# A change to a kernel

A Trainium2 kernel in raw Bass. Each change is traced through the code before it is run; then its result is given, and at the end why.

## The inputs

From the reference program:

~~~python
kernel_name = 'mk_gnn_preln_d2_gnn_r32_f0a046'
~~~

The reference program's inputs, by name, type and shape:

~~~text
x: float32 [3125, 128]
src: int32 [53125]
dst: int32 [53125]
L0_gnn_enc_w1: float32 [128, 128]
L0_gnn_enc_b1: float32 [128]
L0_gnn_enc_w2: float32 [128, 128]
L0_gnn_enc_b2: float32 [128]
L0_gnn_conv_w: float32 [5, 128, 128]
L0_gnn_gru_wih: float32 [384, 128]
L0_gnn_gru_whh: float32 [384, 128]
L0_gnn_gru_bih: float32 [384]
L0_gnn_gru_bhh: float32 [384]
L0_gnn_dec_w1: float32 [128, 128]
L0_gnn_dec_b1: float32 [128]
L0_gnn_dec_w2: float32 [128, 128]
L0_gnn_dec_b2: float32 [128]
L1_gnn_W1: float32 [256, 128]
L1_gnn_b1: float32 [256]
L1_gnn_W2: float32 [128, 256]
L1_gnn_b2: float32 [128]
~~~

## The kernel

This version passes the check below. Parts that the changes do not touch are left out, as marked.

~~~python
import concourse.bass as bass
from concourse import mybir
from contextlib import ExitStack
def gnn_kernel(nc, x, src, dst, enc_w1T, enc_b1, enc_w2T, enc_b2, conv_wT, gru_wihT, gru_whhT,
               gru_bih, gru_bhh, dec_w1T, dec_b1, dec_w2T, dec_b2, l1_w1T, l1_b1, l1_w2T, l1_b2, out):
    F32, F16, BF16, I32 = mybir.dt.float32, mybir.dt.float16, mybir.dt.bfloat16, mybir.dt.int32
    FP8 = mybir.dt.float8e3
    ALU, ACT, AX = mybir.AluOpType, mybir.ActivationFunctionType, mybir.AxisListType
    N, F = x.shape
    E = src.shape[0]
    L = conv_wT.shape[0]
    G = 3 * F
    HID = l1_w1T.shape[1]
    P = 125
    T = N // P
    assert T * P == N
    W = 9
    KW = 3
    PW = 116
    assert KW * PW * W >= N
    DP = KW * PW * W
    RL = 25
    NR = E // RL
    assert NR * RL == E
    SL = 2 * P
    TR = NR - SL // RL + 1
    NS = NR // P
    assert NS * P == NR
    LIMIT = 1000.0
    MAGIC = 12582912.0
    TC = 4
    CH = [(t, min(TC, T - t)) for t in range(0, T, TC)]
    NC = len(CH)
    S0 = 64.0
    S1 = 1024.0
    src_t, dst_t = src.tensor, dst.tensor
    table = nc.dram_tensor("edge_table", (TR, 2 * SL), I32, kind="Internal").ap()
    comb_dram = nc.dram_tensor("comb_scratch", (L, F, G), F32, kind="Internal").ap()
    ctx = ExitStack()
    with ctx:
        def sb(name, shape, dt):
            return ctx.enter_context(nc.sbuf_tensor(name, shape, dt))
        def sem(name):
            return ctx.enter_context(nc.semaphore(name))
        def carve(region, at, shape, dt):
            size = {F32: 4, I32: 4, F16: 2, BF16: 2}[dt]
            n = size
            for s in shape[1:]:
                n *= s
            v = region[0:shape[0], at:at + n].bitcast(dt)
            if len(shape) == 3:
                v = v.rearrange("p (a b) -> p a b", a=shape[1])
            if len(shape) == 4:
                v = v.rearrange("p (a b c) -> p a b c", a=shape[1], b=shape[2])
            return v
        AT = sb("AT", [128, T * DP], FP8)
        CT = sb("CT", [128, T * N + 3], FP8)
        HT = sb("HT", [128, N], F32)
        H16 = sb("H16", [128, 2, T, 2, F], F16)
        AT3 = AT[:, :].rearrange("p (t d) -> p t d", t=T)
        CT3 = CT[:, 0:T * N].rearrange("p (t s) -> p t s", t=T)
# ... lines 62 to 65 left out
        aggS = sb("aggS", [128, TC * P], F32)
        rS = sb("rS", [128, TC * P], F32)
        zS = sb("zS", [128, TC * P], F32)
        nS = sb("nS", [128, TC * P], F32)
        bias = sb("bias", [128, 16], F32)
# ... lines 71 to 74 left out
        deg = sb("deg", [128, T], F32)
        dinv = sb("dinv", [128, T], F32)
        dinvs = sb("dinvs", [128, T], F32)
        stat = sb("stat", [128, TC, 6], F32)
        mv = sb("mv", [128, T, 2], F32)
        lnsc = sb("lnsc", [128, T], F32)
# ... lines 81 to 83 left out
        mhalf = sb("mhalf", [128, T], F32)
        lnb = sb("lnb", [128, T], F32)
        X32 = H16[:, 1, :, :, :].rearrange("p t h f -> p (t h f)").bitcast(F32).rearrange("p (t f) -> p t f", t=T)
        (B_R, B_Z, B_HN, B_IN, B_E1, B_E2, B_D1, B_L1) = range(8)
        PS = [ctx.enter_context(nc.psum_tensor(f"PS{i}", [128, 512], F32)) for i in range(8)]
        o = [0]
        def early(shape, dt):
            size = {F32: 4, I32: 4, F16: 2, BF16: 2}[dt]
            n = size
            for s in shape[1:]:
                n *= s
            v = carve(CT, o[0], shape, dt)
            o[0] += (n + 31) // 32 * 32
            return v
# ... lines 98 to 112 left out
        WB = 4
        J = 2 * WB
# ... lines 115 to 117 left out
        NG = KW * WB // 2
# ... lines 119 to 127 left out
        def late(shape, dt):
            size = {F32: 4, I32: 4, F16: 2, BF16: 2}[dt]
            n = size
            for d in shape[1:]:
                n *= d
            v = carve(AT, p2[0], shape, dt)
            p2[0] += (n + 31) // 32 * 32
            return v
        w1 = late([128, HID], F32)
        w2 = late([128, HID // F, F], F32)
        l1b2 = late([128, F], F32)
        onesL = late([128, 128], F32)
        dinvB = late([128, N], F32)
        diagD = late([P, T, P], F32)
        U32 = late([P, T, F], F32)
        OUT = late([P, T, F], F32)
        V16 = H16[:, 0, :, :, :]
# ... lines 145 to 147 left out
        def spare(r, shape, dt):
            n = 2 if dt == F16 else 4
            for d in shape[1:]:
                n *= d
            v = carve((AT, CT)[r], gp[r], shape, dt)
            gp[r] += (n + 31) // 32 * 32
            return v
        gH, gA, gB, gD, gH1, gH2 = [spare(0, [128, N], F32) for _ in range(6)]
        gX, gU = [spare(1, [P, T, F], F32) for _ in range(2)]
        EC = E // T
# ... lines 158 to 164 left out
        AGG, RB, ZB, NB, IB, TB, CB = (0, 1), 2, 3, 4, 5, 6, 7
        NBLK = T * T
        NCG = (NBLK + 3) // 4
        CPS = 6
        SPOT = [12, 14, 16, 18, 20, 23]
        CHOST = [q for q in range(L * NC) if q < NC or q % NC]
        cgroups = lambda q: ([m for m in range(CPS * CHOST.index(q), CPS * CHOST.index(q) + CPS) if m < NCG]
                             if q in CHOST else [])
        s_tab = sem("s_tab"); s_samp = sem("s_samp"); s_idxl = sem("s_idxl")
# ... lines 174 to 184 left out
        s_S = sem("s_S"); s_agg = sem("s_agg"); s_gN = sem("s_gN"); s_gR = sem("s_gR"); s_gZ = sem("s_gZ")
# ... lines 186 to 189 left out
        s_x1 = sem("s_x1"); s_lsc = sem("s_lsc"); s_diagD = sem("s_diagD"); s_dB = sem("s_dB"); s_dBs = sem("s_dBs")
        s_u = sem("s_u"); s_uhl = sem("s_uhl"); s_1S = sem("s_1S"); s_1a = sem("s_1a"); s_1g = sem("s_1g")
        s_1h = sem("s_1h"); s_1p = sem("s_1p"); s_1hi = sem("s_1hi"); s_1lo = sem("s_1lo")
        s_2S = sem("s_2S"); s_2a = sem("s_2a"); s_2t = sem("s_2t"); s_2o = sem("s_2o"); s_onesL = sem("s_onesL")
        s_chk = sem("s_chk"); s_chksum = sem("s_chksum"); s_flag = sem("s_flag")
        g_x = sem("g_x"); g_w = sem("g_w"); g_mv = sem("g_mv"); g_rs = sem("g_rs"); g_ln = sem("g_ln")
        g_un = sem("g_un"); g_ut = sem("g_ut"); g_utc = sem("g_utc"); g_e1 = sem("g_e1"); g_e1s = sem("g_e1s")
# ... lines 197 to 205 left out
        def evac_block_group(eng, m):
            b0, nb = 4 * m, min(4, NBLK - 4 * m)
            eng.wait_ge(s_cfull, m + 1)
            if 4 * m + nb > T * (T - 1):
                eng.wait_ge(s_deg, T)
            if m < 2:
                eng.wait_ge(s_combst, 16)
            o_, i_ = CT[0:P, b0 * P:(b0 + nb) * P], PS[CB][0:P, 0:nb * P]
            if m % 2 == 0:
                nc.vector.tensor_copy(o_, i_, saturate=False).then_inc(s_cev[0], 1)
            else:
                nc.scalar.activation(o_, i_, ACT.Copy, saturate=False).then_inc(s_cev[1], 1)
        def general_vector(dve):
            n = [0]
            def link(ins):
                n[0] += 1
                ins.then_inc(g_chain, 1)
                dve.wait_ge(g_chain, n[0])
            def norm(k):
                for t in range(T):
                    link(nc.vector.bn_stats(stat[0:P, 0, :], gX[:, t, :]))
                    link(nc.vector.bn_aggr(mv[0:P, t, :], stat[0:P, 0, :]))
                nc.vector.tensor_scalar(mv[0:P, :, 1], mv[0:P, :, 1], 1e-5, None, ALU.add).then_inc(g_mv, 1)
                dve.wait_ge(g_rs, k + 1)
                nc.vector.scalar_tensor_tensor(lnb[0:P, :], mv[0:P, :, 0], -1.0, lnsc[0:P, :], ALU.mult, ALU.mult
                                               ).then_inc(g_ln, 1)
# ... lines 232 to 251 left out
            with dve.Fori(0, L) as l:
# ... lines 253 to 257 left out
                for c, (t0, nt) in enumerate(CH):
                    w = nt * P
                    H = gH[:, t0 * P:t0 * P + w]
# ... lines 261 to 306 left out
        def general_tensor(pe):
            def to_features(k):
                for c, (t0, nt) in enumerate(CH):
                    pe.wait_ge(g_un, k * T + t0 + nt)
                    if k * NC + c >= 1:
                        pe.wait_ge(g_utc, k * NC + c)
                    for j in range(nt):
                        last = nc.tensor.transpose(PS[TB][:, j * P:(j + 1) * P], gU[:, t0 + j, :], ident[0:P, 0:P])
                    last.then_inc(g_ut, 1)
# ... lines 316 to 324 left out
            with pe.Fori(0, L) as l:
                pe.wait_ge(g_cw, l * 16 + 16)
                pe.wait_ge(g_agg, l * 2 + 2)
                for c, (t0, nt) in enumerate(CH):
                    w = nt * P
                    H, A = gH[:, t0 * P:t0 * P + w], gA[:, t0 * P:t0 * P + w]
# ... lines 331 to 372 left out
            def normalized(k):
                act.wait_ge(g_ln, k + 1)
                if k:
                    act.wait_ge(g_ut, NC)
                for t in range(T):
                    nc.scalar.activation(gU[:, t, :], gX[:, t, :], ACT.Relu, bias=lnb[0:P, t:t + 1],
                                         scale=lnsc[0:P, t:t + 1]).then_inc(g_un, 1)
                for c, (t0, nt) in enumerate(CH):
                    act.wait_ge(g_ut, k * NC + c + 1)
                    nc.scalar.activation(gB[:, t0 * P:(t0 + nt) * P], PS[TB][:, 0:nt * P], ACT.Copy).then_inc(g_utc, 1)
# ... lines 383 to 450 left out
                def edge_loads(first):
                    with sp.Fori(0, T) as k:
                        sp.wait_ge(g_ebfree, first + k + 1)
                        sp.dma_start(ebuf[:, 0, :], src.rearrange("(k e) -> k e", e=EC)[bass.ds(k, 1), :]
                                     ).then_inc(g_eb, 16)
                        sp.dma_start(ebuf[:, 1, :], dst.rearrange("(k e) -> k e", e=EC)[bass.ds(k, 1), :]
                                     ).then_inc(g_eb, 16)
# ... lines 458 to 471 left out
        def _(pool):
            pool.memset(mhalf[:, :], -0.5).then_inc(s_mhalf, 1)
            pool.memset(ones, 1.0).then_inc(s_ones, 1)
            pool.memset(ident[:, :], 0.0).then_inc(s_id, 1)
            pool.wait_ge(s_id, 1)
            pool.affine_select(out=ident[:, :], in_=ident[:, :], compare_op=ALU.not_equal, fill=1.0,
                               base=0, pattern=[[-1, 128]], channel_multiplier=1).then_inc(s_id, 1)
# ... lines 479 to 484 left out
            pool.iota(iotaK, [[1, W * T], [0, J]], base=1, channel_multiplier=0,
                      allow_small_or_imprecise_dtypes=True).then_inc(s_iota, 1)
            pool.wait_ge(s_mhalf, 1)
            pool.wait_ge(s_mv, 1)
            pool.tensor_tensor(lnsc[0:P, :], mv[0:P, :, 1], mhalf[0:P, :], ALU.pow).then_inc(s_rs, 1)
            pool.wait_ge(s_idx, 1)
            pool.wait_ge(s_tab, 32)
            for k in range(KW):
                pool.indirect_dma_start(out=Gt[:, k, :], out_offset=None, in_=table[:, :],
                                        in_offset=bass.IndirectOffsetOnAxis(ap=idx[:, k:k + 1], axis=0)
                                        ).then_inc(s_gath[k], 16)
            for c, (t0, nt) in enumerate(CH):
                pool.wait_ge(s_ehi, c + 1)
                pool.tensor_tensor(H16[0:P, 0, t0:t0 + nt, 1, :],
                                   yS[0:P, 0:nt * F].rearrange("p (t f) -> p t f", t=nt),
                                   H16[0:P, 0, t0:t0 + nt, 0, :], ALU.subtract).then_inc(s_elo, 1)
            pool.wait_ge(s_mv, 2)
            pool.tensor_tensor(dinv[0:P, :], deg[0:P, :], mhalf[0:P, :], ALU.pow).then_inc(s_rs, 1)
            pool.tensor_tensor(lnsc[0:P, :], mv[0:P, :, 1], mhalf[0:P, :], ALU.pow).then_inc(s_rs, 1)
            pool.wait_ge(s_S, L * NC)
            pool.memset(onesL, 1.0).then_inc(s_onesL, 1)
            pool.wait_ge(s_flag, 1)
            with pool.If(pool.value_load(flag[0:1, 0:1], min_val=0, max_val=1000) > 0):
                for k in range(2):
                    pool.wait_ge(g_mv, k + 1)
                    pool.tensor_tensor(lnsc[0:P, :], mv[0:P, :, 1], mhalf[0:P, :], ALU.pow).then_inc(g_rs, 1)
                pool.wait_ge(g_deg, 1)
                pool.tensor_tensor(gD, gD, mhalf[:, 0:1].to_broadcast([128, N]), ALU.pow).then_inc(g_dinv, 1)
        @block.vector
        def _(dve):
            n = [0]
            def link(ins):
                n[0] += 1
                ins.then_inc(s_chain, 1)
                dve.wait_ge(s_chain, n[0])
            dve.wait_ge(s_x, 16)
            def norm_stats(t0, t1):
                for t in range(t0, t1):
                    last = nc.vector.bn_stats(stat[0:P, t - t0, :], X32[0:P, t, :])
                link(last)
                for t in range(t0, t1):
                    last = nc.vector.bn_aggr(mv[0:P, t, :], stat[0:P, t - t0, :])
                link(last)
            for t0, nt in CH:
                norm_stats(t0, t0 + nt)
            nc.vector.tensor_scalar(mv[0:P, :, 1], mv[0:P, :, 1], 1e-5, None, ALU.add).then_inc(s_mv, 1)
            dve.wait_ge(s_rs, 1)
            nc.vector.scalar_tensor_tensor(lnb[0:P, :], mv[0:P, :, 0], -1.0, lnsc[0:P, :], ALU.mult, ALU.mult
                                           ).then_inc(s_ln, 1)
# ... lines 534 to 569 left out
            link(nc.vector.scalar_tensor_tensor(tf, kf, 1.0, tf, ALU.is_ge, ALU.mult))
            nc.vector.scalar_tensor_tensor(kf, kf, float(W), tf, ALU.is_le, ALU.mult).then_inc(s_keys, 1)
            dve.wait_ge(s_ktr, 1)
            for c in range(2):
# ... lines 574 to 588 left out
            def decoded(c):
                t0, nt = CH[c]
                if c == 0:
                    dve.wait_ge(s_x2, 16)
                dve.wait_ge(s_d2, c + 1)
                y = yS[0:P, 0:nt * F].rearrange("p (t f) -> p t f", t=nt)
                nc.vector.tensor_tensor(y, PS[CB][0:P, 0:nt * F].rearrange("p (t f) -> p t f", t=nt),
                                        dec2b[0:P, :].unsqueeze(1).to_broadcast([P, nt, F]),
                                        ALU.add).then_inc(s_d2b, 1)
                dve.wait_ge(s_sg, c + 1)
                link(nc.vector.tensor_tensor(X32[0:P, t0:t0 + nt, :], X32[0:P, t0:t0 + nt, :], y, ALU.add))
                dve.sem_inc(s_x1, 1)
                norm_stats(t0, t0 + nt)
            def decoded_tail():
                decoded(NC - 1)
                dve.wait_ge(s_deg, T)
                link(nc.vector.tensor_reduce(chk[0:P, 0:1], deg[0:P, :], AX.X, ALU.add))
                nc.vector.tensor_scalar(deg[0:P, :], deg[0:P, :], 1.0, 1.0, ALU.add, ALU.max)
                nc.vector.tensor_scalar(mv[0:P, :, 1], mv[0:P, :, 1], 1e-5, None, ALU.add).then_inc(s_mv, 1)
                dve.wait_ge(s_rs, 3)
                nc.vector.tensor_scalar(dinvs[0:P, :], dinv[0:P, :], S0, None, ALU.mult)
                link(nc.vector.scalar_tensor_tensor(lnsc[0:P, :], dinv[0:P, :], S1, lnsc[0:P, :], ALU.mult, ALU.mult))
                nc.vector.scalar_tensor_tensor(lnb[0:P, :], mv[0:P, :, 0], -1.0, lnsc[0:P, :], ALU.mult, ALU.mult
                                               ).then_inc(s_lsc, 1)
                dve.wait_ge(s_S, L * NC)
                nc.vector.tensor_tensor(diagD, ident[0:P, 0:P].unsqueeze(1).to_broadcast([P, T, P]),
                                        dinv[0:P, :].unsqueeze(2).to_broadcast([P, T, P]),
                                        ALU.mult).then_inc(s_diagD, 1)
                for c, (t0, nt) in enumerate(CH):
                    dve.wait_ge(s_u, t0 + nt)
                    hi, lo = V16[0:P, t0:t0 + nt, 0, :], V16[0:P, t0:t0 + nt, 1, :]
                    link(nc.vector.tensor_copy(hi, U32[:, t0:t0 + nt, :]))
                    nc.vector.tensor_tensor(lo, U32[:, t0:t0 + nt, :], hi, ALU.subtract).then_inc(s_uhl, 1)
                dve.wait_ge(s_wts1, 48)
                dve.wait_ge(s_u, T)
                link(nc.vector.tensor_tensor(X32[0:P], X32[0:P], l1b2[0:P, :].unsqueeze(1).to_broadcast([P, T, F]),
                                             ALU.add))
                dve.wait_ge(s_dBs, NC)
                for c in range(NC + 2):
                    if c < NC:
                        n0, w = CH[c][0] * P, CH[c][1] * P
                        dve.wait_ge(s_1S, c + 1)
                        if c >= 1:
                            dve.wait_ge(s_1g, 2 * c)
                        nc.vector.scalar_tensor_tensor(aggS[:, 0:w], PS[AGG[c % 2]][:, 0:w], 1.0 / S1,
                                                       dinvB[:, n0:n0 + w], ALU.mult, ALU.mult).then_inc(s_1a, 1)
                    if c >= 2:
                        t0, nt = CH[c - 2]
                        dve.wait_ge(s_1hi, c - 1)
                        for j in range(nt):
                            last = nc.vector.scalar_tensor_tensor(
                                Z16[:, t0 + j, 1, :], PS[IB][0:P, j * F:j * F + F], dinvs[0:P, t0 + j:t0 + j + 1],
                                Z16[:, t0 + j, 0, :], ALU.mult, ALU.subtract)
                        last.then_inc(s_1lo, 1)
                link(nc.vector.tensor_reduce(chk[0:P, 2:3], Z16[:, :, 0, :], AX.XY, ALU.max, apply_absolute_value=True))
                nc.vector.tensor_scalar(chk[0:P, 2:3], chk[0:P, 2:3], LIMIT * S0, None, ALU.is_gt).then_inc(s_chk, 1)
                dve.wait_ge(s_chksum, 1)
                nc.vector.tensor_scalar(flag_f[:, 0:1], PS[RB][0:1, 0:1], float(E), None, ALU.not_equal)
                nc.vector.tensor_copy(flag_f[:, 1:2], PS[RB][0:1, 1:2])
                link(nc.vector.tensor_copy(flag_f[:, 2:3], PS[RB][0:1, 2:3]))
                link(nc.vector.tensor_reduce(flag_f[:, 3:4], flag_f[:, 0:3], AX.X, ALU.add))
                nc.vector.tensor_copy(flag[:, :], flag_f[:, 3:4]).then_inc(s_flag, 1)
                for c, (t0, nt) in enumerate(CH):
                    dve.wait_ge(s_2t, c + 1)
                    for j in range(nt):
                        last = nc.vector.scalar_tensor_tensor(
                            OUT[:, t0 + j, :], PS[TB][0:P, j * F:j * F + F], dinv[0:P, t0 + j:t0 + j + 1],
                            X32[0:P, t0 + j, :], ALU.mult, ALU.add)
                    last.then_inc(s_2o, 1)
            link(nc.vector.memset(chk[:, :], 0.0))
            dve.wait_ge(s_elo, NC)
            link(nc.vector.tensor_reduce(chk[:, 1:2], HT[:, :], AX.X, ALU.max, apply_absolute_value=True))
            link(nc.vector.tensor_scalar(chk[:, 1:2], chk[:, 1:2], LIMIT, None, ALU.is_gt))
            for l in range(L):
                for c in range(NC + 2):
# ... lines 664 to 668 left out
                    if 1 <= c <= NC:
                        n0, w = CH[c - 1][0] * P, CH[c - 1][1] * P
                        H = HT[:, n0:n0 + w]
                        dve.wait_ge(s_gN, q)
                        dve.wait_ge(s_r, q)
                        nc.vector.scalar_tensor_tensor(rS[:, 0:w], PS[NB][:, 0:w], bias[:, B_HN:B_HN + 1],
                                                       rS[:, 0:w], ALU.add, ALU.mult).then_inc(s_t1, 1)
                        dve.wait_ge(s_t1, q)
                        dve.wait_ge(s_gI, q)
                        nc.vector.tensor_tensor(rS[:, 0:w], PS[IB][:, 0:w], rS[:, 0:w], ALU.add).then_inc(s_t2, 1)
                    if c >= 2 and l < L - 1:
                        t0, nt = CH[c - 2]
                        dve.wait_ge(s_hi, q - 1)
                        nc.vector.scalar_tensor_tensor(
                            H16[0:P, (l + 1) % 2, t0:t0 + nt, 1, :],
                            PS[TB][0:P, 0:nt * F].rearrange("p (t f) -> p t f", t=nt), S0,
                            H16[0:P, (l + 1) % 2, t0:t0 + nt, 0, :], ALU.mult, ALU.subtract).then_inc(s_lo, 1)
                    if 1 <= c <= NC:
                        dve.wait_ge(s_n, q)
# ... lines 688 to 691 left out
                            link(last)
                            last = nc.vector.tensor_scalar(H, H, 0.0, None, ALU.max)
                        last.then_inc(s_h, 1)
                    if l == L - 1 and c >= 3:
                        decoded(c - 3)
            decoded_tail()
            dve.wait_ge(s_flag, 1)
            with dve.If(dve.value_load(flag[0:1, 0:1], min_val=0, max_val=1000) > 0):
                general_vector(dve)
        @block.tensor
        def _(pe):
# ... lines 703 to 766 left out
            def aggregate(bank, w, n0, adj, halves, c, groups=(), loops=False, ready=None, between=None):
                m = list(groups)
                for t in range(T):
                    if between is not None and t % TC == 0:
                        between(t // TC)
                    if ready is not None and t % TC == 0:
                        pe.wait_ge(*ready(t // TC))
                    for h in range(2):
                        last = nc.tensor.matmul(PS[bank][:, 0:w], halves[0:P, t, h, :], adj[0:P, t, n0:n0 + w],
                                                start=(t == 0 and h == 0), stop=(t == T - 1 and h == 1 and not loops))
                    if m and t in SPOT:
                        block_group(m.pop(0))
                if loops:
                    t0, nt = CH[c]
                    for j in range(nt):
                        for h in range(2):
                            last = nc.tensor.matmul(PS[bank][:, j * P:(j + 1) * P], halves[0:P, t0 + j, h, :],
                                                    ident16[0:P, 0:P], start=False, stop=(j == nt - 1 and h == 1))
                return last
            def block_group(m):
                if m >= 1:
                    pe.wait_ge(s_cev[(m - 1) % 2], (m - 1) // 2 + 1)
                b0, nb = 4 * m, min(4, NBLK - 4 * m)
                for j in range(nb):
                    tr, tc = divmod(b0 + j, T)
                    last = nc.tensor.matmul(PS[CB][0:P, j * P:(j + 1) * P], AT3[0:P, tc, tr * P:(tr + 1) * P],
                                            ident16[0:P, 0:P], start=True, stop=True)
                last.then_inc(s_cfull, 1)
            def gates(l, q, c):
                n0, w = CH[c][0] * P, CH[c][1] * P
                H = HT[:, n0:n0 + w]
                cl = comb[:, l % 2, :]
                pe.wait_ge(s_r, q) if q else None
                nc.tensor.matmul(PS[RB][:, 0:w], whh[:, 0:F], H, start=True, stop=False)
                pe.wait_ge(s_z, q) if q else None
                nc.tensor.matmul(PS[ZB][:, 0:w], whh[:, F:2 * F], H, start=True, stop=False)
                pe.wait_ge(s_t1, q) if q else None
                nc.tensor.matmul(PS[NB][:, 0:w], whh[:, 2 * F:G], H, start=True, stop=True).then_inc(s_gN, 1)
                pe.wait_ge(s_agg, q + 1)
                if c == 0:
                    pe.wait_ge(s_comb[l % 2], 16 * (l // 2 + 1))
                nc.tensor.matmul(PS[RB][:, 0:w], cl[:, 0:F], aggS[:, 0:w], start=False, stop=True).then_inc(s_gR, 1)
                nc.tensor.matmul(PS[ZB][:, 0:w], cl[:, F:2 * F], aggS[:, 0:w], start=False, stop=True).then_inc(s_gZ, 1)
                pe.wait_ge(s_t2, q) if q else None
                nc.tensor.matmul(PS[IB][:, 0:w], cl[:, 2 * F:G], aggS[:, 0:w], start=True, stop=True).then_inc(s_gI, 1)
            def decode1(c):
                n0, w = CH[c][0] * P, CH[c][1] * P
                pe.wait_ge(s_h, (L - 1) * NC + c + 1)
                if c == 0:
                    pe.wait_ge(s_lo, (L - 1) * NC)
                else:
                    pe.wait_ge(s_d1s, c)
                nc.tensor.matmul(PS[TB][:, 0:w], dec1[:, :], HT[:, n0:n0 + w], start=True, stop=True).then_inc(s_d1, 1)
            def decode2(c):
                t0, nt = CH[c]
                pe.wait_ge(s_d1s, c + 1)
                if c == 0:
                    pe.wait_ge(s_cev[0], (NCG + 1) // 2)
                    pe.wait_ge(s_cev[1], NCG // 2)
                else:
                    pe.wait_ge(s_d2b, c)
                for j in range(nt):
                    last = nc.tensor.matmul(PS[CB][0:P, j * F:(j + 1) * F], HT[:, (t0 + j) * P:(t0 + j + 1) * P],
                                            dec2[:, :], start=True, stop=True)
                last.then_inc(s_d2, 1)
            pe.wait_ge(s_winfree, NG + PW // WB * NG)
            pe.wait_ge(s_elo, NC)
            pe.wait_ge(s_id16, 1)
            def state_back(l, c):
                t0, nt = CH[c]
                q = l * NC + c
                pe.wait_ge(s_h, q + 1)
                if q >= 1:
                    pe.wait_ge(s_lo, q)
                for j in range(nt):
                    last = nc.tensor.transpose(PS[TB][0:P, j * F:(j + 1) * F],
                                               HT[:, (t0 + j) * P:(t0 + j + 1) * P], ident[:, :])
                last.then_inc(s_tr, 1)
            def last_chunks(l):
                def step(g):
                    if g == 3:
                        gates(l, (l + 1) * NC - 1, NC - 1)
                    if g == NC - 2:
                        state_back(l, NC - 2)
                    if g == NC - 1:
                        state_back(l, NC - 1)
                return step
            for l in range(L):
                for c in range(NC + (2 if l == L - 1 else 0)):
                    q = l * NC + c
                    if c < NC:
                        n0, w = CH[c][0] * P, CH[c][1] * P
                        if q >= 2:
                            pe.wait_ge(s_agg, q - 1)
                        ready = between = None
                        if c == 0 and l >= 1:
                            ready = lambda g: (s_lo, (l - 1) * NC + g + 1)
                            between = last_chunks(l - 1)
                        aggregate(AGG[q % 2], w, n0, AT3, H16[:, l % 2], c, cgroups(q), ready=ready,
                                  between=between).then_inc(s_S, 1)
                    if 1 <= c <= NC:
                        gates(l, q - 1, c - 1)
                    if 2 <= c and l < L - 1:
                        state_back(l, c - 2)
                    if l == L - 1:
                        if c >= 2:
                            decode1(c - 2)
                        if c >= 3:
                            decode2(c - 3)
            decode2(NC - 1)
            pe.wait_ge(s_onesL, 1)
            pe.wait_ge(s_diagD, 1)
            for c, (t0, nt) in enumerate(CH):
                if c >= 2:
                    pe.wait_ge(s_dBs, c - 1)
                nc.tensor.matmul(PS[RB + c % 2][:, 0:nt * P], onesL[0:P, :],
                                 diagD[:, t0:t0 + nt, :].rearrange("p a b -> p (a b)"),
                                 start=True, stop=True).then_inc(s_dB, 1)
            pe.wait_ge(s_wts1, 48)
            pe.wait_ge(s_dBs, NC)
            for c in range(NC + 2):
                if c < NC:
                    n0, w = CH[c][0] * P, CH[c][1] * P
                    if c >= 2:
                        pe.wait_ge(s_1a, c - 1)
                    aggregate(AGG[c % 2], w, n0, CT3, V16, c, loops=True,
                              ready=(lambda g: (s_uhl, g + 1)) if c == 0 else None).then_inc(s_1S, 1)
                if 1 <= c <= NC:
                    w = CH[c - 1][1] * P
                    pe.wait_ge(s_1a, c)
                    if c >= 2:
                        pe.wait_ge(s_1h, 2 * (c - 1))
                    for k in range(HID // F):
                        nc.tensor.matmul(PS[RB + k][:, 0:w], w1[:, k * F:(k + 1) * F], aggS[:, 0:w],
                                         start=True, stop=True).then_inc(s_1g, 1)
                if c >= 2:
                    nt = CH[c - 2][1]
                    pe.wait_ge(s_1h, 2 * (c - 1))
                    if c >= 3:
                        pe.wait_ge(s_1lo, c - 2)
                    for j in range(nt):
                        for k in range(HID // F):
                            last = nc.tensor.matmul(PS[IB][0:P, j * F:(j + 1) * F],
                                                    (rS, zS)[k][:, j * P:(j + 1) * P], w2[:, k, :],
                                                    start=(k == 0), stop=(k == 1))
                    last.then_inc(s_1p, 1)
            for c in range(NC + 1):
                if c == 2:
                    pe.wait_ge(s_chk, 1)
                    nc.tensor.matmul(PS[RB][0:1, 0:3], onesL[:, 0:1], chk[:, 0:3], start=True, stop=True
                                     ).then_inc(s_chksum, 1)
                if c < NC:
                    n0, w = CH[c][0] * P, CH[c][1] * P
                    if c >= 2:
                        pe.wait_ge(s_2a, c - 1)
                    aggregate(AGG[c % 2], w, n0, CT3, Z16, c, loops=True,
                              ready=(lambda g: (s_1lo, g + 1)) if c == 0 else None).then_inc(s_2S, 1)
                if c >= 1:
                    nt = CH[c - 1][1]
                    pe.wait_ge(s_2a, c)
                    if c >= 2:
                        pe.wait_ge(s_2o, c - 1)
                    for j in range(nt):
                        last = nc.tensor.transpose(PS[TB][0:P, j * F:(j + 1) * F], aggS[:, j * P:(j + 1) * P],
                                                   ident[:, :])
                    last.then_inc(s_2t, 1)
            pe.wait_ge(s_flag, 1)
            with pe.If(pe.value_load(flag[0:1, 0:1], min_val=0, max_val=1000) > 0):
                general_tensor(pe)
        @block.scalar
        def _(act):
            def decode_sig(c):
                nt = CH[c][1]
                act.wait_ge(s_d2b, c + 1)
                nc.scalar.activation(yS[0:P, 0:nt * F], yS[0:P, 0:nt * F], ACT.Sigmoid).then_inc(s_sg, 1)
            ndeg = [0]
            def degree(t):
                if ndeg[0] == 0:
                    act.wait_ge(s_combst, 16)
                else:
                    act.wait_ge(s_deg, ndeg[0])
                ndeg[0] += 1
                nc.scalar.activation(CT3[0:P, T - 1, :], AT3[0:P, t, 0:N], ACT.Copy, saturate=False,
                                     accum_out=deg[0:P, t:t + 1]).then_inc(s_deg, 1)
            act.wait_ge(s_ln, 1)
            for t in range(T):
                nc.scalar.activation(X32[0:P, t, :], X32[0:P, t, :], ACT.Relu, bias=lnb[0:P, t:t + 1],
                                     scale=lnsc[0:P, t:t + 1]).then_inc(s_xn, 1)
            act.wait_ge(s_wts, 14 * 16)
            for s in range(NC + 3):
                if s < NC:
                    w = CH[s][1] * P
                    act.wait_ge(s_eX, s + 1)
                    if s >= 1:
                        act.wait_ge(s_e1, s)
                    nc.scalar.activation(aggS[:, 0:w], PS[5][:, 0:w], ACT.Copy).then_inc(s_eXs, 1)
                if 1 <= s <= NC:
                    w = CH[s - 1][1] * P
# ... lines 965 to 997 left out
            for l in range(L):
                for c in range(NC + 2):
# ... lines 1000 to 1025 left out
                    if c >= 2 and l < L - 1:
                        t0, nt = CH[c - 2]
                        act.wait_ge(s_tr, q - 1)
                        nc.scalar.activation(H16[0:P, (l + 1) % 2, t0:t0 + nt, 0, :],
                                             PS[TB][0:P, 0:nt * F].rearrange("p (t f) -> p t f", t=nt),
                                             ACT.Copy, scale=S0).then_inc(s_hi, 1)
                    if 1 <= c <= NC:
                        act.wait_ge(s_t2, q)
# ... lines 1034 to 1039 left out
                                             ).then_inc(s_d1s, 1)
                    if l == L - 1 and c >= 3:
                        decode_sig(c - 3)
            decode_sig(NC - 1)
            act.wait_ge(s_lsc, 1)
            for t in range(T):
                nc.scalar.activation(U32[:, t, :], X32[0:P, t, :], ACT.Relu, bias=lnb[0:P, t:t + 1],
                                     scale=lnsc[0:P, t:t + 1]).then_inc(s_u, 1)
            for c, (t0, nt) in enumerate(CH):
                act.wait_ge(s_dB, c + 1)
                nc.scalar.activation(dinvB[:, t0 * P:(t0 + nt) * P], PS[RB + c % 2][:, 0:nt * P], ACT.Copy
                                     ).then_inc(s_dBs, 1)
            for c in range(1, NC + 2):
                if c <= NC:
                    w = CH[c - 1][1] * P
                    for k in range(HID // F):
                        act.wait_ge(s_1g, 2 * (c - 1) + k + 1)
                        if c >= 2:
                            act.wait_ge(s_1p, c - 1)
                        nc.scalar.activation((rS, zS)[k][:, 0:w], PS[RB + k][:, 0:w], ACT.Relu,
                                             bias=bias[:, B_L1 + k:B_L1 + k + 1]).then_inc(s_1h, 1)
                if c >= 1 and c <= NC:
                    t0, nt = CH[c - 1]
                    act.wait_ge(s_1p, c)
                    for j in range(nt):
                        last = nc.scalar.activation(Z16[:, t0 + j, 0, :], PS[IB][0:P, j * F:j * F + F], ACT.Copy,
                                                    scale=dinvs[0:P, t0 + j:t0 + j + 1])
                    last.then_inc(s_1hi, 1)
            for c in range(NC):
                w = CH[c][1] * P
                act.wait_ge(s_2S, c + 1)
                if c >= 1:
                    act.wait_ge(s_2t, c)
                nc.scalar.activation(aggS[:, 0:w], PS[AGG[c % 2]][:, 0:w], ACT.Copy, scale=1.0 / S0
                                     ).then_inc(s_2a, 1)
            act.wait_ge(s_flag, 1)
            with act.If(act.value_load(flag[0:1, 0:1], min_val=0, max_val=1000) > 0):
                general_scalar(act)
_IN = ['x', 'src', 'dst', 'enc_w1T', 'enc_b1', 'enc_w2T', 'enc_b2', 'conv_wT', 'gru_wihT', 'gru_whhT',
       'gru_bih', 'gru_bhh', 'dec_w1T', 'dec_b1', 'dec_w2T', 'dec_b2', 'l1_w1T', 'l1_b1', 'l1_w2T', 'l1_b2']
def layout(inputs):
# ... lines 1081 to 1085 left out
    H = g('gru_whh').shape[1]
# ... lines 1087 to 1098 left out
def kernel(**inputs):
    import numpy as np
    import concourse.bacc as bacc
    from concourse.bass_utils import run_bass_kernel_spmd
    nc = bacc.Bacc("TRN2", target_bir_lowering=False, num_devices=1)
    arrays = layout(inputs)
    args = [nc.dram_tensor(f"in_{n}", arrays[n].shape, mybir.dt.from_np(arrays[n].dtype),
                           kind="ExternalInput").ap() for n in _IN]
    out = nc.dram_tensor("out", inputs['x'].shape, mybir.dt.float32, kind="ExternalOutput").ap()
    gnn_kernel(nc, *args, out)
    r = run_bass_kernel_spmd(nc, [{f"in_{n}": arrays[n] for n in _IN}], core_ids=[0])
    return np.asarray(r.results[0]["out"])
~~~

## The check

Each version is built for the chip and then run in the instruction-level simulator with its race detector on. The run must end, and the outputs must be finite and agree with the reference within bounds. A version can fail by a data race, a semaphore race, a deadlock, NaN or inf, wrong values, a read of memory that it has not written, or a refusal by the build. The simulator fills memory that was never written with NaN and refuses most reads of bytes that still belong to an earlier tile. The race detector takes semaphore waits and drains, with what follows from them, as order. Queue order serves between TensorE's matmuls and transposes, except in the row-tile case below; on another engine it does not order a compute instruction's write after an earlier compute instruction's read, whatever the distance. It also counts as data races, when nothing orders them, two engines on one PSUM bank and 32-partition quadrant, reads included; two matmuls from different row tiles of one tiling mode into one bank and quadrant; and two Pool instructions in which different Q7 cores both read or both write the same 16 partitions, the cores being counted from each operand's start partition. A wait on an engine's compute instruction covers its earlier compute instructions. Most reads of SBUF or PSUM bytes last written under another tensor's name are refused, padding included.

## Change 1, to the kernel above

~~~diff
--- before.py
+++ after.py
@@ -165,9 +165,9 @@
         AGG, RB, ZB, NB, IB, TB, CB = (0, 1), 2, 3, 4, 5, 6, 7
         NBLK = T * T
         NCG = (NBLK + 3) // 4
-        CPS = 6
-        SPOT = [12, 14, 16, 18, 20, 23]
-        CHOST = [q for q in range(L * NC) if q < NC or q % NC]
+        CPS = 7
+        SPOT = [10, 12, 14, 16, 18, 20, 23]
+        CHOST = [q for q in range(L * NC) if (q == 0 or q % NC) and q % NC < NC - 1]
         cgroups = lambda q: ([m for m in range(CPS * CHOST.index(q), CPS * CHOST.index(q) + CPS) if m < NCG]
                              if q in CHOST else [])
         s_tab = sem("s_tab"); s_samp = sem("s_samp"); s_idxl = sem("s_idxl")
@@ -190,7 +190,7 @@
         s_x1 = sem("s_x1"); s_lsc = sem("s_lsc"); s_diagD = sem("s_diagD"); s_dB = sem("s_dB"); s_dBs = sem("s_dBs")
         s_u = sem("s_u"); s_uhl = sem("s_uhl"); s_1S = sem("s_1S"); s_1a = sem("s_1a"); s_1g = sem("s_1g")
         s_1h = sem("s_1h"); s_1p = sem("s_1p"); s_1hi = sem("s_1hi"); s_1lo = sem("s_1lo")
-        s_2S = sem("s_2S"); s_2a = sem("s_2a"); s_2t = sem("s_2t"); s_2o = sem("s_2o"); s_onesL = sem("s_onesL")
+        s_2S = sem("s_2S"); s_2a = sem("s_2a"); s_2t = sem("s_2t"); s_2o = sem("s_2o"); s_onesL = sem("s_onesL"); s_uh = sem("s_uh")
         s_chk = sem("s_chk"); s_chksum = sem("s_chksum"); s_flag = sem("s_flag")
         g_x = sem("g_x"); g_w = sem("g_w"); g_mv = sem("g_mv"); g_rs = sem("g_rs"); g_ln = sem("g_ln")
         g_un = sem("g_un"); g_ut = sem("g_ut"); g_utc = sem("g_utc"); g_e1 = sem("g_e1"); g_e1s = sem("g_e1s")
@@ -500,9 +500,16 @@
                                    H16[0:P, 0, t0:t0 + nt, 0, :], ALU.subtract).then_inc(s_elo, 1)
             pool.wait_ge(s_mv, 2)
             pool.tensor_tensor(dinv[0:P, :], deg[0:P, :], mhalf[0:P, :], ALU.pow).then_inc(s_rs, 1)
-            pool.tensor_tensor(lnsc[0:P, :], mv[0:P, :, 1], mhalf[0:P, :], ALU.pow).then_inc(s_rs, 1)
+            for c, (t0, nt) in enumerate(CH):
+                pool.wait_ge(s_mv, 3 + c)
+                pool.tensor_tensor(lnsc[0:P, t0:t0 + nt], mv[0:P, t0:t0 + nt, 1], mhalf[0:P, 0:nt], ALU.pow
+                                   ).then_inc(s_rs, 1)
             pool.wait_ge(s_S, L * NC)
             pool.memset(onesL, 1.0).then_inc(s_onesL, 1)
+            for c, (t0, nt) in enumerate(CH):
+                pool.wait_ge(s_uh, c + 1)
+                pool.tensor_tensor(V16[0:P, t0:t0 + nt, 1, :], U32[:, t0:t0 + nt, :], V16[0:P, t0:t0 + nt, 0, :],
+                                   ALU.subtract).then_inc(s_uhl, 1)
             pool.wait_ge(s_flag, 1)
             with pool.If(pool.value_load(flag[0:1, 0:1], min_val=0, max_val=1000) > 0):
                 for k in range(2):
@@ -597,40 +604,44 @@
                                         ALU.add).then_inc(s_d2b, 1)
                 dve.wait_ge(s_sg, c + 1)
                 link(nc.vector.tensor_tensor(X32[0:P, t0:t0 + nt, :], X32[0:P, t0:t0 + nt, :], y, ALU.add))
-                dve.sem_inc(s_x1, 1)
                 norm_stats(t0, t0 + nt)
-            def decoded_tail():
-                decoded(NC - 1)
+                nc.vector.tensor_scalar(mv[0:P, t0:t0 + nt, 1], mv[0:P, t0:t0 + nt, 1], 1e-5, None, ALU.add
+                                        ).then_inc(s_mv, 1)
+                dve.wait_ge(s_rs, 2 + c + 1)
+                sc = lnsc[0:P, t0:t0 + nt]
+                link(nc.vector.scalar_tensor_tensor(sc, dinv[0:P, t0:t0 + nt], S1, sc, ALU.mult, ALU.mult))
+                nc.vector.scalar_tensor_tensor(lnb[0:P, t0:t0 + nt], mv[0:P, t0:t0 + nt, 0], -1.0, sc,
+                                               ALU.mult, ALU.mult).then_inc(s_lsc, 1)
+            def degrees():
                 dve.wait_ge(s_deg, T)
                 link(nc.vector.tensor_reduce(chk[0:P, 0:1], deg[0:P, :], AX.X, ALU.add))
-                nc.vector.tensor_scalar(deg[0:P, :], deg[0:P, :], 1.0, 1.0, ALU.add, ALU.max)
-                nc.vector.tensor_scalar(mv[0:P, :, 1], mv[0:P, :, 1], 1e-5, None, ALU.add).then_inc(s_mv, 1)
-                dve.wait_ge(s_rs, 3)
-                nc.vector.tensor_scalar(dinvs[0:P, :], dinv[0:P, :], S0, None, ALU.mult)
-                link(nc.vector.scalar_tensor_tensor(lnsc[0:P, :], dinv[0:P, :], S1, lnsc[0:P, :], ALU.mult, ALU.mult))
-                nc.vector.scalar_tensor_tensor(lnb[0:P, :], mv[0:P, :, 0], -1.0, lnsc[0:P, :], ALU.mult, ALU.mult
-                                               ).then_inc(s_lsc, 1)
-                dve.wait_ge(s_S, L * NC)
+                nc.vector.tensor_scalar(deg[0:P, :], deg[0:P, :], 1.0, 1.0, ALU.add, ALU.max).then_inc(s_mv, 1)
+                dve.wait_ge(s_rs, 2)
+                link(nc.vector.tensor_scalar(dinvs[0:P, :], dinv[0:P, :], S0, None, ALU.mult))
+            def high_half(c):
+                t0, nt = CH[c]
+                dve.wait_ge(s_u, t0 + nt)
+                nc.vector.tensor_copy(V16[0:P, t0:t0 + nt, 0, :], U32[:, t0:t0 + nt, :]).then_inc(s_uh, 1)
+            def decoded_tail():
+                high_half(1)
+                decoded(NC - 1)
+                for c in range(2, NC):
+                    high_half(c)
                 nc.vector.tensor_tensor(diagD, ident[0:P, 0:P].unsqueeze(1).to_broadcast([P, T, P]),
                                         dinv[0:P, :].unsqueeze(2).to_broadcast([P, T, P]),
                                         ALU.mult).then_inc(s_diagD, 1)
-                for c, (t0, nt) in enumerate(CH):
-                    dve.wait_ge(s_u, t0 + nt)
-                    hi, lo = V16[0:P, t0:t0 + nt, 0, :], V16[0:P, t0:t0 + nt, 1, :]
-                    link(nc.vector.tensor_copy(hi, U32[:, t0:t0 + nt, :]))
-                    nc.vector.tensor_tensor(lo, U32[:, t0:t0 + nt, :], hi, ALU.subtract).then_inc(s_uhl, 1)
                 dve.wait_ge(s_wts1, 48)
                 dve.wait_ge(s_u, T)
                 link(nc.vector.tensor_tensor(X32[0:P], X32[0:P], l1b2[0:P, :].unsqueeze(1).to_broadcast([P, T, F]),
                                              ALU.add))
-                dve.wait_ge(s_dBs, NC)
                 for c in range(NC + 2):
                     if c < NC:
                         n0, w = CH[c][0] * P, CH[c][1] * P
                         dve.wait_ge(s_1S, c + 1)
+                        dve.wait_ge(s_dBs, c + 1)
                         if c >= 1:
                             dve.wait_ge(s_1g, 2 * c)
-                        nc.vector.scalar_tensor_tensor(aggS[:, 0:w], PS[AGG[c % 2]][:, 0:w], 1.0 / S1,
+                        nc.vector.scalar_tensor_tensor(aggS[:, 0:w], PS[AGG[(c + 1) % 2]][:, 0:w], 1.0 / S1,
                                                        dinvB[:, n0:n0 + w], ALU.mult, ALU.mult).then_inc(s_1a, 1)
                     if c >= 2:
                         t0, nt = CH[c - 2]
@@ -692,7 +703,11 @@
                             link(last)
                             last = nc.vector.tensor_scalar(H, H, 0.0, None, ALU.max)
                         last.then_inc(s_h, 1)
+                    if l == L - 1 and c == 0:
+                        degrees()
                     if l == L - 1 and c >= 3:
+                        if c == NC + 1:
+                            high_half(0)
                         decoded(c - 3)
             decoded_tail()
             dve.wait_ge(s_flag, 1)
@@ -844,15 +859,15 @@
                 last.then_inc(s_tr, 1)
             def last_chunks(l):
                 def step(g):
-                    if g == 3:
+                    if g == 2:
                         gates(l, (l + 1) * NC - 1, NC - 1)
+                    if g == NC - 3:
+                        state_back(l, NC - 2)
                     if g == NC - 2:
-                        state_back(l, NC - 2)
-                    if g == NC - 1:
                         state_back(l, NC - 1)
                 return step
             for l in range(L):
-                for c in range(NC + (2 if l == L - 1 else 0)):
+                for c in range(NC + (l == L - 1)):
                     q = l * NC + c
                     if c < NC:
                         n0, w = CH[c][0] * P, CH[c][1] * P
@@ -869,47 +884,70 @@
                     if 2 <= c and l < L - 1:
                         state_back(l, c - 2)
                     if l == L - 1:
-                        if c >= 2:
+                        if 2 <= c <= NC:
                             decode1(c - 2)
-                        if c >= 3:
+                        if 3 <= c <= NC:
                             decode2(c - 3)
-            decode2(NC - 1)
-            pe.wait_ge(s_onesL, 1)
-            pe.wait_ge(s_diagD, 1)
-            for c, (t0, nt) in enumerate(CH):
+            def last_decodes(g):
+                if g == 1:
+                    decode1(NC - 1)
+                    decode2(NC - 2)
+                if g == 2:
+                    decode2(NC - 1)
+            def column_scales():
+                pe.wait_ge(s_onesL, 1)
+                pe.wait_ge(s_diagD, 1)
+                for c, (t0, nt) in enumerate(CH):
+                    if c >= 2:
+                        pe.wait_ge(s_dBs, c - 1)
+                    nc.tensor.matmul(PS[RB + c % 2][:, 0:nt * P], onesL[0:P, :],
+                                     diagD[:, t0:t0 + nt, :].rearrange("p a b -> p (a b)"),
+                                     start=True, stop=True).then_inc(s_dB, 1)
+            def expand(c):
+                w = CH[c][1] * P
+                pe.wait_ge(s_1a, c + 1)
+                if c == 0:
+                    pe.wait_ge(s_wts1, 48)
+                    pe.wait_ge(s_dBs, NC)
+                else:
+                    pe.wait_ge(s_1h, 2 * c)
+                for k in range(HID // F):
+                    nc.tensor.matmul(PS[RB + k][:, 0:w], w1[:, k * F:(k + 1) * F], aggS[:, 0:w],
+                                     start=True, stop=True).then_inc(s_1g, 1)
+            def project(c):
+                nt = CH[c][1]
+                pe.wait_ge(s_1h, 2 * (c + 1))
+                if c >= 1:
+                    pe.wait_ge(s_1lo, c)
+                for j in range(nt):
+                    for k in range(HID // F):
+                        last = nc.tensor.matmul(PS[IB][0:P, j * F:(j + 1) * F],
+                                                (rS, zS)[k][:, j * P:(j + 1) * P], w2[:, k, :],
+                                                start=(k == 0), stop=(k == 1))
+                last.then_inc(s_1p, 1)
+            def last_projections(g):
+                if g == 1:
+                    expand(NC - 1)
+                if g == 2:
+                    project(NC - 2)
+                if g == 4:
+                    project(NC - 1)
+            pe.wait_ge(s_agg, L * NC - 1)
+            for c in range(NC):
+                n0, w = CH[c][0] * P, CH[c][1] * P
                 if c >= 2:
-                    pe.wait_ge(s_dBs, c - 1)
-                nc.tensor.matmul(PS[RB + c % 2][:, 0:nt * P], onesL[0:P, :],
-                                 diagD[:, t0:t0 + nt, :].rearrange("p a b -> p (a b)"),
-                                 start=True, stop=True).then_inc(s_dB, 1)
-            pe.wait_ge(s_wts1, 48)
-            pe.wait_ge(s_dBs, NC)
-            for c in range(NC + 2):
-                if c < NC:
-                    n0, w = CH[c][0] * P, CH[c][1] * P
-                    if c >= 2:
-                        pe.wait_ge(s_1a, c - 1)
-                    aggregate(AGG[c % 2], w, n0, CT3, V16, c, loops=True,
-                              ready=(lambda g: (s_uhl, g + 1)) if c == 0 else None).then_inc(s_1S, 1)
-                if 1 <= c <= NC:
-                    w = CH[c - 1][1] * P
-                    pe.wait_ge(s_1a, c)
-                    if c >= 2:
-                        pe.wait_ge(s_1h, 2 * (c - 1))
-                    for k in range(HID // F):
-                        nc.tensor.matmul(PS[RB + k][:, 0:w], w1[:, k * F:(k + 1) * F], aggS[:, 0:w],
-                                         start=True, stop=True).then_inc(s_1g, 1)
+                    pe.wait_ge(s_1a, c - 1)
+                if c == 1:
+                    pe.wait_ge(s_agg, L * NC)
+                aggregate(AGG[(c + 1) % 2], w, n0, CT3, V16, c, loops=True,
+                          ready=(lambda g: (s_uhl, g + 1)) if c == 0 else None,
+                          between=last_decodes if c == 0 else None).then_inc(s_1S, 1)
+                if c == 0:
+                    column_scales()
+                if c >= 1:
+                    expand(c - 1)
                 if c >= 2:
-                    nt = CH[c - 2][1]
-                    pe.wait_ge(s_1h, 2 * (c - 1))
-                    if c >= 3:
-                        pe.wait_ge(s_1lo, c - 2)
-                    for j in range(nt):
-                        for k in range(HID // F):
-                            last = nc.tensor.matmul(PS[IB][0:P, j * F:(j + 1) * F],
-                                                    (rS, zS)[k][:, j * P:(j + 1) * P], w2[:, k, :],
-                                                    start=(k == 0), stop=(k == 1))
-                    last.then_inc(s_1p, 1)
+                    project(c - 2)
             for c in range(NC + 1):
                 if c == 2:
                     pe.wait_ge(s_chk, 1)
@@ -917,10 +955,13 @@
                                      ).then_inc(s_chksum, 1)
                 if c < NC:
                     n0, w = CH[c][0] * P, CH[c][1] * P
-                    if c >= 2:
+                    if c < 2:
+                        pe.wait_ge(s_1a, NC - 1 + c)
+                    else:
                         pe.wait_ge(s_2a, c - 1)
                     aggregate(AGG[c % 2], w, n0, CT3, Z16, c, loops=True,
-                              ready=(lambda g: (s_1lo, g + 1)) if c == 0 else None).then_inc(s_2S, 1)
+                              ready=(lambda g: (s_1lo, g + 1)) if c == 0 else None,
+                              between=last_projections if c == 0 else None).then_inc(s_2S, 1)
                 if c >= 1:
                     nt = CH[c - 1][1]
                     pe.wait_ge(s_2a, c)
@@ -948,6 +989,14 @@
                 ndeg[0] += 1
                 nc.scalar.activation(CT3[0:P, T - 1, :], AT3[0:P, t, 0:N], ACT.Copy, saturate=False,
                                      accum_out=deg[0:P, t:t + 1]).then_inc(s_deg, 1)
+            def second_input(c):
+                t0, nt = CH[c]
+                if c == 0:
+                    act.wait_ge(s_S, L * NC)
+                act.wait_ge(s_lsc, c + 1)
+                for t in range(t0, t0 + nt):
+                    nc.scalar.activation(U32[:, t, :], X32[0:P, t, :], ACT.Relu, bias=lnb[0:P, t:t + 1],
+                                         scale=lnsc[0:P, t:t + 1]).then_inc(s_u, 1)
             act.wait_ge(s_ln, 1)
             for t in range(T):
                 nc.scalar.activation(X32[0:P, t, :], X32[0:P, t, :], ACT.Relu, bias=lnb[0:P, t:t + 1],
@@ -1040,11 +1089,11 @@
                                              ).then_inc(s_d1s, 1)
                     if l == L - 1 and c >= 3:
                         decode_sig(c - 3)
+                    if l == L - 1 and c >= NC:
+                        second_input(c - NC)
             decode_sig(NC - 1)
-            act.wait_ge(s_lsc, 1)
-            for t in range(T):
-                nc.scalar.activation(U32[:, t, :], X32[0:P, t, :], ACT.Relu, bias=lnb[0:P, t:t + 1],
-                                     scale=lnsc[0:P, t:t + 1]).then_inc(s_u, 1)
+            for c in range(2, NC):
+                second_input(c)
             for c, (t0, nt) in enumerate(CH):
                 act.wait_ge(s_dB, c + 1)
                 nc.scalar.activation(dinvB[:, t0 * P:(t0 + nt) * P], PS[RB + c % 2][:, 0:nt * P], ACT.Copy
~~~

### Trace

1. The hunks in order.
   - Constants: `CPS`, `SPOT` and `CHOST` change, so different aggregations host the block transposes in bank `CB`.
   - Semaphores: `s_uh` is added.
   - Pool: one `lnsc` pow becomes one per chunk, gated by `s_mv` 3+c. A new loop after `onesL` writes the low half of `V16` and raises `s_uhl`.
   - Vector: `decoded` does its own `mv`/`lnsc`/`lnb` work per chunk. `degrees` and `high_half` are new, and the low-half subtract, the `s_x1` increment and one `s_S` wait go. `aggS` is read from the swapped `AGG` bank, and `s_dBs` is waited per chunk.
   - Vector main loop: `degrees` at c == 0 of the last layer, `high_half(0)` at c == NC+1.
   - Tensor: `last_chunks` runs one step earlier. The last layer stops at c = NC. The remaining decodes move into `last_decodes`, called inside the first aggregation over `CT3`. Scales, expand and project are reorganised, and `last_projections` sits inside the second.
   - Scalar: `second_input(c)` replaces the single `U32` loop.

2. Sizes. P = 125, and `KW * PW * W` = 3132 must cover N. PW = 115 would give only 3105, so N = 3125 fits, giving T = 25 and NC = 7, with chunks of 4,4,4,4,4,4,1. NBLK = 625 and NCG = 157. The old 6 groups per host need L of at least 5 to reach 157 (L = 4 gives 25 hosts, 150 groups). L = 5 is used below.

3. Do all block groups still get a host? New `CHOST` holds q = 0 and q%7 in 1..5: 1 + 5·5 = 26 hosts, 182 places. Group 156 has index 22, which is q = 30, in the last layer before `decode2(0)`. `SPOT` has seven entries for seven groups, all below 25. All 157 are hosted; the evacuation loops are partly left out.

4. Is the first `CT3` aggregation safe on its bank? With c = 0 it uses `AGG[(c + 1) % 2]` = bank 1. The last main user of bank 1 is q = 33, evacuated at `s_agg` 34, and `pe.wait_ge(s_agg, L * NC - 1)` waits for 34. Chunk 1 uses bank 0, last used by q = 34, and waits for 35. `AGG[(c + 1) % 2]` in the vector code matches. Closed by these two waits.

5. Does losing `dve.wait_ge(s_S, L * NC)` expose `diagD`, which lies in AT? All `high_half` calls precede `diagD`, each waiting `s_u`. `second_input(0)` raises `s_u` only after `act.wait_ge(s_S, L * NC)`. The order follows through those waits, and also covers the write of `V16` over the half of H16 that the last layer reads.

6. Semaphore counts on `s_mv` and `s_rs`. The start gives `s_mv` 1, `degrees` gives 2, `decoded(c)` gives 3+c. Pool answers with `s_rs` 2 for `dinv` and 3+c per chunk, and the vector side waits `s_rs` for 2+c+1. Numerically they match, each with one producer.

7. Are the new scalings ordered on the vector engine? `norm_stats` ends in `link`, the `mv` add is followed by Pool's round trip, and the `lnsc` product is linked before `lnb`. `deg` is read under a `link` before its overwrite. No unordered pair appears there.

8. Who now raises `s_uhl`? Only Pool's new loop: `pool.wait_ge(s_uh, c + 1)` then the subtract with `.then_inc(s_uhl, 1)`. Its place on the Pool stream matters: it stands after
   `for c, (t0, nt) in enumerate(CH): pool.wait_ge(s_mv, 3 + c)`,
   after `pool.wait_ge(s_S, L * NC)` and after the `onesL` memset. Pool therefore reaches the first `s_uhl` increment only once `s_mv` has reached 3 + 6 = 9.

9. What brings `s_mv` to 9? First trip: `decoded(0)` gives 3, from `decode2(0)` at c = 3 of the tensor loop. Middle: the last-layer loop ends at c = NC = 7, running `decode1(5)` and `decode2(4)`, so `decoded(4)` gives 7. Values 8 and 9 come from `decoded(5)` and `decoded(6)`, which begin with `dve.wait_ge(s_d2, c + 1)`, that is `s_d2` 6 and 7. Those are raised by `decode2(5)` and `decode2(6)`.

10. Where are those two issued? `last_decodes`: at g == 1 `decode1(NC - 1)` and `decode2(NC - 2)`, at g == 2 `decode2(NC - 1)`. In `aggregate`, for t = 0: `between(0)` does nothing, then `pe.wait_ge(*ready(0))` is `pe.wait_ge(s_uhl, 1)`. Only at t = 4 does `between(1)` run.

11. Can anything break the circle? The tensor stream stands at `s_uhl` 1 before issuing `decode2(5)`. Pool gets past `s_mv` 7 (c = 4) and stands at `s_mv` 8. The vector stream does give `s_uh` 1: `high_half(0)` comes before `decoded(5)` at c = 8, and `s_u` 4 comes from `second_input(0)`, whose needs (`s_S` 35, `s_lsc` 1) are met. It then stands in `decoded(5)` at `s_d2` 6. Each Pool wait is executed in stream order, so the ready `s_uh` does not help. The Trainium skill says that engines have their own instruction streams and synchronise only through semaphores; no other stream supplies a missing increment. The three wait on each other on every schedule.

12. Does the size assumption carry this? For any NC with more than two chunks, `decode2(NC - 2)` lies behind `s_uhl` 1 and Pool's loop needs it first. The circle does not depend on L.

13. Remaining places. `last_chunks` earlier: `state_back(5)` at g = 4 precedes the `s_lo` 6 wait at g = 5, and `state_back(6)` at g = 5 precedes that at g = 6. `last_projections`: `project(5)` at g = 2 precedes the wait for `s_1lo` 6 at g = 5, and `project(6)` at g = 4 precedes that for 7 at g = 6. Neither circles. `s_x1` has no printed waiter. The scalar `degree` calls that `degrees` waits for are left out.

14. Weighing. Banks, AT reuse and counts close by quoted waits. The fault found is certain: Pool does all seven `lnsc` chunks before the first low half, while the last two chunks' decodes are queued behind that low half. The run should stop with tensor on `s_uhl`, Pool on `s_mv` and vector on `s_d2`. No earlier race was found in the printed lines, so a deadlock is the forecast.

Verdict before the run: it deadlocks (chance of passing: 3 in 100).

### Result

The version deadlocked.

~~~text
DeadlockException: Deadlock detected!
simulate(): machine quiescent with 55 timeline(s) still parked — deadlock:
  core 0 I-1281: parked on SemWait { wait: SyncWait { sync_type: semaphore, id: 167, ant_name: Some("s_d2"), wait_mode: sem_ge_imm, wait_value: Some(6), wait_reg: None }, receive_overhead_ns: 7 }
  core 0 I-274: parked on SemWait { wait: SyncWait { sync_type: semaphore, id: 121, ant_name: Some("s_mv"), wait_mode: sem_ge_imm, wait_value: Some(8), wait_reg: None }, receive_overhead_ns: 35 }
[cut]
~~~

## Trying a fix

Step 11 found it: `s_d2` 6 is the vector stream in `decoded(5)`, `s_mv` 8 is Pool at pow 5; the tensor entry is cut. Step 10 gives a second need: `decode2(6)` follows `s_uhl` 2. Pool must place low halves 0 and 1 before pows 5 and 6.

~~~diff
--- before.py
+++ after.py
@@ -501,14 +501,20 @@
             pool.wait_ge(s_mv, 2)
             pool.tensor_tensor(dinv[0:P, :], deg[0:P, :], mhalf[0:P, :], ALU.pow).then_inc(s_rs, 1)
-            for c, (t0, nt) in enumerate(CH):
+            def low_half(c):
+                t0, nt = CH[c]
+                pool.wait_ge(s_uh, c + 1)
+                pool.tensor_tensor(V16[0:P, t0:t0 + nt, 1, :], U32[:, t0:t0 + nt, :], V16[0:P, t0:t0 + nt, 0, :],
+                                   ALU.subtract).then_inc(s_uhl, 1)
+            for c, (t0, nt) in enumerate(CH):
+                if c == NC - 2:
+                    pool.wait_ge(s_S, L * NC)
+                    pool.memset(onesL, 1.0).then_inc(s_onesL, 1)
+                if c >= NC - 2:
+                    low_half(c - (NC - 2))
                 pool.wait_ge(s_mv, 3 + c)
                 pool.tensor_tensor(lnsc[0:P, t0:t0 + nt], mv[0:P, t0:t0 + nt, 1], mhalf[0:P, 0:nt], ALU.pow
                                    ).then_inc(s_rs, 1)
-            pool.wait_ge(s_S, L * NC)
-            pool.memset(onesL, 1.0).then_inc(s_onesL, 1)
-            for c, (t0, nt) in enumerate(CH):
-                pool.wait_ge(s_uh, c + 1)
-                pool.tensor_tensor(V16[0:P, t0:t0 + nt, 1, :], U32[:, t0:t0 + nt, :], V16[0:P, t0:t0 + nt, 0, :],
-                                   ALU.subtract).then_inc(s_uhl, 1)
+            for c in range(2, NC):
+                low_half(c)
             pool.wait_ge(s_flag, 1)
             with pool.If(pool.value_load(flag[0:1, 0:1], min_val=0, max_val=1000) > 0):
~~~

`high_half(0)` allows low half 0, whose `s_uhl` 1 releases `decode2(5)`. After pow 5, `high_half(1)` and low half 1 release `decode2(6)`. Both new Pool waits precede the decode they enable, and all counts keep one producer and the same order. The rest of the tail appears ordered by quoted waits. The risk is a fault that the deadlock hid, in the left-out loads or in a left-out waiter for the removed `s_x1` increment. Chance of passing: 85 in 100.

The patched version passed the check.

The run confirms that the circle is gone and that no second fault follows in the simulator; the patched version was not run on a chip. The patch cures the fault: Pool now does low halves 0 and 1 before pows 5 and 6, as the decodes need. It gives up no order that could run, since pows 5 and 6 need decodes that stand behind low halves 0 and 1. The rest of the change stays, and neither the left-out loads nor a left-out waiter for `s_x1`, feared in the forecast, raised a fault.

## Why change 1 failed

The rule is that a stream cannot pass an unmet wait, so a ready `s_uh` is of no use while Pool stands at an earlier wait in its own stream. The unchanged kernel issued `decode2(NC - 1)` before the first `CT3` aggregation, and the vector engine raised `s_uhl` after all decodes. The Trainium skill (Architecture) gives each engine its own stream, synchronised only by semaphores, so a chip would likely hang too (not run).

The trace in hindsight. The forecast was right, and for the real cause. Steps 8 to 11 decided it, and they hold. Step 2 took N = 3125 from a bound that only caps it, and L = 5 as the least; the printed inputs settle both (`x` is [3125, 128], `L0_gnn_conv_w` is [5, 128, 128]), the parked wait of `decoded(NC - 2)` fits NC = 7, and L does not matter to the circle. Steps 3 and 13 lean on left-out evacuation loops and `degree` calls. The vector engine parked past `high_half(0)` and `degrees` shows that `s_u` 4 and `s_deg` were met, and the patched version passed, so neither hid a further fault that the check finds.

To carry over. When work is moved behind a wait, list what the engine that raises that semaphore must wait for earlier in its own stream, and check that none of it depends on the moved work, directly or through other engines.
